# A change to a kernel

A Trainium2 kernel in raw Bass. Each change is traced through the code before it is run; then its result is given, and at the end why.

## The inputs

From the reference program:

~~~python
kernel_name = 'mk_macaron_d4_jaxref_r8_1ab274'
~~~

The reference program's inputs, by name, type and shape:

~~~text
L0_attn_x: float32 [1, 2048, 128]
L0_attn_w_qkv: float32 [128, 384]
L0_attn_w_out: float32 [128, 128]
L0_attn_pos_bias: float32 [44, 16]
L0_attn_scale_embed: float32 [44, 8]
L0_attn_if_gain: float32 [16]
L0_ffn_w_gate: float32 [352, 128]
L0_ffn_w_up: float32 [352, 128]
L0_ffn_w_down: float32 [128, 352]
L1_attn_wq: float32 [128, 128]
L1_attn_bq: float32 [128]
L1_attn_wk: float32 [128, 128]
L1_attn_bk: float32 [128]
L1_attn_wv: float32 [128, 128]
L1_attn_bv: float32 [128]
L1_attn_wo: float32 [128, 128]
L1_attn_bo: float32 [128]
L1_ffn_wqkv: float32 [2, 128, 1536]
L1_ffn_q_scale: float32 [2, 64]
L1_ffn_k_scale: float32 [2, 64]
L1_ffn_wo: float32 [2, 512, 128]
L1_ffn_ln_g: float32 [2, 128]
L1_ffn_ln_b: float32 [2, 128]
L1_ffn_w1: float32 [2, 128, 682]
L1_ffn_b1: float32 [2, 682]
L1_ffn_w2: float32 [2, 341, 128]
L1_ffn_b2: float32 [2, 128]
L2_attn_Wq: float32 [128, 128]
L2_attn_bq: float32 [128]
L2_attn_Wk: float32 [128, 128]
L2_attn_bk: float32 [128]
L2_attn_Wv: float32 [128, 128]
L2_attn_bv: float32 [128]
L2_attn_Wo: float32 [128, 128]
L2_attn_bo: float32 [128]
L2_ffn_w_router: float32 [8, 128]
L2_ffn_w1: float32 [128, 2048]
L2_ffn_w2: float32 [2048, 128]
L3_attn_Wq: float32 [128, 128]
L3_attn_bq: float32 [128]
L3_attn_Wk: float32 [128, 128]
L3_attn_bk: float32 [128]
L3_attn_Wv: float32 [128, 128]
L3_attn_bv: float32 [128]
L3_attn_Wp: float32 [128, 128]
L3_attn_bp: float32 [128]
L3_attn_rel_bias_table: float32 [32, 16]
L3_ffn_Wr: float32 [128, 8]
L3_ffn_br: float32 [8]
L3_ffn_W1: float32 [8, 128, 512]
L3_ffn_b1: float32 [8, 512]
L3_ffn_W2: float32 [8, 512, 128]
L3_ffn_b2: float32 [8, 128]
~~~

## The kernel

This version passes the check below. Parts that the changes do not touch are left out, as marked.

~~~python
from contextlib import ExitStack
import numpy as np
import concourse.bass as bass
from concourse import mybir
ALU = mybir.AluOpType
ACT = mybir.ActivationFunctionType
AXX = mybir.AxisListType.X
F32 = mybir.dt.float32
BF16 = mybir.dt.bfloat16
I32 = mybir.dt.int32
N = 2048
NT = 16
# ... lines 13 to 15 left out
NEG = -1.0e30
# ... lines 17 to 19 left out
def const_arrays():
# ... lines 21 to 41 left out
    first = np.where(k < 0, f(NEG), band).astype(f)
    c["c_band"] = np.concatenate([band, first], axis=1)
    half = np.arange(0, 64, 2, dtype=f)
    inv = (f(1) / np.power(f(10000), half / f(64))).astype(f)
    fr = np.arange(N, dtype=f)[:, None] * inv[None, :]
    base = (half + f(0.4 * 64)) / f(1.4 * 64)
# ... lines 48 to 62 left out
    copy = np.arange(128) // 8 % 4
    c["c_rep"] = np.stack([copy == 0, -1.0 * (copy >= 2), -1.0 * (copy % 2 == 1), copy > 0], 1).astype(f)
# ... lines 65 to 67 left out
    hot = np.zeros((32, 2, 384), f)
    neg = np.zeros((16, 2, 384), f)
    for y in range(383):
        for v, dl in ((0, 255 - y), (1, y - 127)):
            if dl >= 0:
                hot[bucket[dl], v, y] += 1
                hot[31, v, y] -= 1
            else:
                neg[:, v, y] = NEG
    c["c_hot"] = hot.reshape(32, 768)
    c["c_neg"] = neg.reshape(16, 768)
    return c
class Queue:
    def __init__(self, sem):
        self.sem, self.count, self.items, self.waited = sem, 0, [], {}
    def wait(self, *tokens):
        for t in tokens:
            if not t:
                continue
            if isinstance(t, list):
                self.wait(*t)
            elif self.waited.get(t[0].num, 0) < t[1]:
                self.waited[t[0].num] = t[1]
                self.items.append(lambda e, t=t: e.wait_ge(t[0], t[1]))
    def do(self, fn, *tokens):
        self.wait(*tokens)
        self.count += 1
        self.items.append(lambda e: fn(e).then_inc(self.sem, 1))
        return (self.sem, self.count)
    def now(self):
        return (self.sem, self.count) if self.count else None
    def tt(self, o, a, b, op, *w):
        return self.do(lambda e: e.tensor_tensor(o, a, b, op), *w)
# ... lines 101 to 104 left out
    def stt(self, o, a, s, b, op0, op1, *w):
        return self.do(lambda e: e.scalar_tensor_tensor(o, a, s, b, op0, op1), *w)
    def red(self, o, a, op, *w, neg=None, mag=None):
        return self.do(lambda e: e.tensor_reduce(o, a, AXX, op, negate=neg, apply_absolute_value=mag), *w)
    def copy(self, o, a, *w):
        return self.do(lambda e: e.tensor_copy(o, a), *w)
    def act(self, o, a, f, *w, bias=0.0, scale=1.0, acc=None):
        return self.do(lambda e: e.activation(o, a, f, bias=bias, scale=scale, accum_out=acc), *w)
    def fill(self, o, v, *w):
        return self.do(lambda e: e.memset(o, v), *w)
    def recip(self, o, a, *w):
        return self.do(lambda e: e.reciprocal(o, a), *w)
    def mm(self, parts, *w):
        def fn(e):
            for o, l, r, a, z in parts:
                last = e.matmul(o, l, r, start=a, stop=z, skip_group_check=True)
            return last
        return self.do(fn, *w)
# ... lines 123 to 129 left out
class DmaSem:
    def __init__(self, sem):
        self.sem, self.count = sem, 0
    def load(self, q, o, a, *w):
        q.wait(*w)
        self.count += 16
        q.items.append(lambda e: e.dma_start(o, a).then_inc(self.sem, 16))
        return (self.sem, self.count)
class Arena:
    def __init__(self, t, size):
        self.t, self.size, self.at = t, size, 0
    def f32(self, *shape, parts=128):
        n = int(np.prod(shape))
        a = self.t[0:parts, self.at:self.at + n]
        self.at += n + (n & 1)
        assert self.at <= self.size, ("arena", self.at, self.size)
        return shaped(a, shape)
    def bf16(self, *shape, parts=128):
        n = int(np.prod(shape))
        m = (n + 1) // 2
        a = self.t[0:parts, self.at:self.at + m].bitcast(BF16)
        self.at += m + (m & 1)
        assert self.at <= self.size, ("arena", self.at, self.size)
        return shaped(a[:, 0:n], shape)
# ... lines 154 to 159 left out
def bc(a, shape, *at):
    for x in at:
# ... lines 162 to 165 left out
def build(nc, I, out, scr):
    ctx = ExitStack()
    with ctx:
# ... lines 169 to 173 left out
        g.I, g.scr = I, scr
# ... lines 175 to 177 left out
        g.C = sb("C", 128 * 4 + 16 + 128)
        g.identb = ctx.enter_context(nc.sbuf_tensor("identb", [128, 128], BF16))
        g.st = shaped(sb("st", 96)[:, :], (NT, 6))
        g.mv = shaped(sb("mv", 32)[:, :], (NT, 2))
        g.rs = sb("rs", 16)
        g.half = sb("halves", 16)
        g.wr = Arena(sb("WR", 4200), 4200)
        g.ar = Arena(sb("AR", 41500), 41500)
        ps = ctx.enter_context(nc.psum_tensor("ps", [128, 4096], F32))
        g.ps = ps
# ... lines 188 to 193 stand in the diff
        g.d_x, g.d_c, g.d_w, g.d_out, g.d_scr, g.d_w2 = (
            DmaSem(sem(n)) for n in ("d_x", "d_c", "d_w", "d_out", "d_scr", "d_w2"))
        g.d_st = [DmaSem(sem("d_st%d" % i)) for i in range(2)]
        g.d_ms = [DmaSem(sem("d_ms%d" % i)) for i in range(4)]
        g.d_ps = [DmaSem(sem("d_ps%d" % i)) for i in range(4)]
        g.d_h, g.d_r, g.d_b = (DmaSem(sem(n)) for n in ("d_h", "d_r", "d_b"))
        g.t_x = g.d_x.load(S, g.X, I["L0_attn_x"])
        g.t_c = g.d_c.load(S, g.C[:, :], I["c_mats"])
        g.ident, g.anti, g.shift, g.carry = (g.C[:, 128 * i:128 * i + 128] for i in range(4))
        g.blk = g.C[:, 512:528]
        g.blk8 = g.C[:, 528:656]
        g.t_half = V.fill(g.half[:, :], -0.5)
        V.copy(g.identb[:, :], g.ident, g.t_c)
        barrier(g)
        stages = [l0_ffn, l0_attn, l0_ffn, l1_ffn, l1_attn, l1_ffn,
                  l2_ffn, l2_attn, l2_ffn, l3_ffn, l3_attn, l3_ffn]
        for stage in stages:
            g.ar.at = 0
            stage(g)
            barrier(g)
        t = g.d_out.load(S, out, g.X, g.V.now(), g.A.now(), g.G.now())
        S.wait(t, *[(d.sem, d.count) for d in [g.d_scr] + g.d_ps])
        block = ctx.enter_context(nc.Block())
        @block.vector
        def _(e):
# ... lines 219 to 221 left out
        def _(e):
# ... lines 223 to 225 left out
        def _(e):
# ... lines 227 to 229 left out
        def _(e):
# ... lines 231 to 233 left out
        def _(e):
            for f in S.items:
                f(e)
        assert max(q.count for q in (V, A, G, P, S)) < 60000
def barrier(g):
    tokens = [q.now() for q in (g.V, g.A, g.G, g.P)]
    for q in (g.V, g.A, g.G, g.P, g.S):
        q.wait(*tokens)
    g.free = [None] * 8
def statistics(g, src, c, *w):
    V, G = g.V, g.G
    ts = [V.do(lambda e, k=k: e.bn_stats(g.st[:, 4 * c + k, :], src[k]), *w) for k in range(4)]
    for k in range(4):
        t = V.do(lambda e, k=k: e.bn_aggr(g.mv[:, 4 * c + k, :], g.st[:, 4 * c + k, :]), ts[k])
    cols = slice(4 * c, 4 * c + 4)
    t = V.ts(g.rs[:, cols], g.mv[:, cols, 1], 1e-5, None, ALU.add, None, t)
    return G.tt(g.rs[:, cols], g.rs[:, cols], g.half[:, cols], ALU.pow, t, g.t_half)
def center(g, src, dst, c, t):
    return [g.V.ts(dst[k], src[k], g.mv[:, 4 * c + k, 0:1], g.rs[:, 4 * c + k:4 * c + k + 1], ALU.subtract, ALU.mult, t)
# ... lines 253 to 255 left out
def normalize(g, src, dst, *w):
# ... lines 257 to 260 left out
    def stat(c):
        return early[c] if c in early else statistics(g, four(src, c), c, *w)
    t = stat(0)
    for c in range(1, 5):
        n = stat(c) if c < 4 else None
        out += center(g, four(src, c - 1), four(dst, c - 1), c - 1, t)
        t = n
    return out
def turn(g, src, dst, ready, scale=None, bias=None, shifted=False, banks=(0, 1)):
    A, V, P = g.A, g.V, g.P
    out = []
    for c in range(4):
        b = banks[c % len(banks)]
        t = P.tr([(g.bank[b][:, 128 * k:128 * k + 128], src[:, 4 * c + k, :]) for k in range(4)],
                 g.ident, g.free[b], ready[4 * c:4 * c + 4])
        cols = slice(512 * c, 512 * c + 512)
        if shifted:
            a = A.act(dst[0:64, cols], g.bank[b][0:64, :], ACT.Copy, t)
            v = V.copy(dst[64:128, 512 * c + 1:512 * c + 513], g.bank[b][64:128, :], t)
            g.free[b] = [a, v]
            out.append([a, v])
        elif scale is not None:
            g.free[b] = A.act(dst[:, cols], g.bank[b], ACT.Identity, t, scale=scale, bias=bias)
            out.append(g.free[b])
        else:
            g.free[b] = A.act(dst[:, cols], g.bank[b], ACT.Copy, t)
            out.append(g.free[b])
    return out
def quant(g, dst, src, ng, m, *w):
    V, G = g.V, g.G
# ... lines 291 to 293 left out
    t = V.red(s, src, ALU.max, *w, mag=True)
    t1 = V.ts(r, s, (1.0 / 6.0) * (1.0 + 2.0 ** -22), 1e-12, ALU.mult, ALU.max, t)
    ts = V.ts(s, s, 1.0 / 6.0, 1e-12, ALU.mult, ALU.max, t)
    t = V.recip(r, r, t1)
    t = V.tt(a, src, bc(r, sh, 2), ALU.mult, t)
    t2 = V.stt(b, a, SPLIT, a, ALU.mult, ALU.subtract, t)
    t3 = g.A.act(c, a, ACT.Abs, t)
    t3 = V.ts(ai, c, 1.0, None, ALU.is_lt, None, t3)
    t2 = V.stt(b, a, SPLIT, b, ALU.mult, ALU.subtract, t2)
# ... lines 303 to 305 left out
def l0_ffn(g):
    V, A, G, P, S = g.V, g.A, g.G, g.P, g.S
    ar = g.ar
    if not g.l0_ready:
        g.l0_ready = True
        g.wr.at = 0
# ... lines 312 to 315 left out
        tz = V.fill(W[:, 0:768], 0.0)
# ... lines 317 to 324 left out
        for k in range(2):
            tp = P.tr([(g.bank[k][:, 128 * m:128 * m + min(128, 352 - 128 * m)], wq[0:min(128, 352 - 128 * m), 3 * k + m, :])
                       for m in range(3)], g.ident, t)
            A.act(g.wgu[:, 352 * k:352 * k + 352], g.bank[k][:, 0:352], ACT.Copy, tp)
        tp = P.tr([(g.bank[2][0:min(128, 352 - 128 * m), 128 * m:128 * m + 128],
                    W[:, 768 + 128 * m:768 + min(352, 128 * m + 128)]) for m in range(3)], g.ident)
        A.act(g.wdt[:, 0:2, :], g.bank[2][:, 0:256].rearrange("p (a b) -> p a b", a=2), ACT.Copy, tp)
        t = A.act(g.wdt[0:96, 2, :], g.bank[2][0:96, 256:384], ACT.Copy, tp)
# ... lines 333 to 336 left out
    m = [(ar.f32(88, 16), ar.f32(88, 16), ar.f32(88, 16), ar.f32(88), ar.f32(88)) for _ in range(1)]
    tn = normalize(g, g.X, g.XN, g.t_x)
    tx = []
    for c in range(4):
        x4 = g.XN[:, 4 * c:4 * c + 4, :].rearrange("p a (b k) -> p (a b) k", k=16)
        mm = [z[:, 0:32] for z in m[0]]
        t = quant(g, x4, x4, 32, mm, tn[4 * c:4 * c + 4], V.now())
# ... lines 344 to 349 left out
    def up(c):
        for k in range(4):
# ... lines 352 to 354 left out
            tg = P.mm([(g.bank[b][:, 0:352], lt, g.wgu[:, 0:352], True, True)], g.free[b], tT[c])
            tu = P.mm([(g.bank[b + 1][:, 0:352], lt, g.wgu[:, 352:704], True, True)], g.free[b + 1])
# ... lines 357 to 393 left out
def l0_attn(g):
    V, A, G, P, S = g.V, g.A, g.G, g.P, g.S
    ar = g.ar
    I = g.I
# ... lines 398 to 414 left out
    SM = ar.f32(4, NJ, 16)
    mx = ar.f32(4, 16)
    sm = ar.f32(4, 16)
    EP = ar.bf16(4, NJ, 3, 16)
# ... lines 419 to 436 left out
    tn = normalize(g, g.X, g.XN)
# ... lines 438 to 447 left out
    g.free[2] = g.free[3] = [g.free[2], g.free[3]]
# ... lines 449 to 452 left out
    def score_steps(c):
# ... lines 454 to 461 left out
        def gather(j, first, last):
            gr, b = j // 8, j // 8 % 2
# ... lines 464 to 472 left out
        for gr in range(6):
# ... lines 474 to 482 left out
    def soft_steps(c):
# ... lines 484 to 506 left out
        def split(k):
            t = G.tt(SM[:, k, :, :], SM[:, k, :, :], EP[:, k, :, 0, :], ALU.subtract, tkn[k])
            t1 = A.act(EP[:, k, :, 1, :], SM[:, k, :, :], ACT.Copy, t)
# ... lines 510 to 530 left out
    def value_steps(c):
        pair = {}
        def spread(j):
            b = 5 + j % 2
            t = P.mm([(g.bank[b], sel[:, j % 2, :], ET[:, c % 2, j // 2, :], True, True)], tet[c, j // 2],
                     g.free[b], tsel)
            s = j % NPR
            o = PAD + 512 * c - OFFS[j]
            pair[j] = V.tt(PV[s], g.bank[b], VT[:, o:o + 512], ALU.mult, t, pvf[s], tv, tq[:c + 1])
            g.free[b] = pair[j]
            if j == NJ - 1:
                etf[c % 2] = t
            if j % 2:
                pair[j] = G.tt(PV[s - 1], PV[s - 1], PV[s], ALU.add, pair[j], pair[j - 1])
                pvf[s] = pair[j]
# ... lines 546 to 571 left out
def weave(*lists):
    order = sorted((a + (b - a) * (i + 0.5) / len(x), k, i) for k, (x, a, b) in enumerate(lists) for i in range(len(x)))
    for _, k, i in order:
        lists[k][0][i]()
def l1_ffn(g):
    V, A, G, P, S = g.V, g.A, g.G, g.P, g.S
    ar = g.ar
    I = g.I
    tn = normalize(g, g.X, g.XN)
# ... lines 581 to 587 left out
    for l in range(2):
        ar.at = mark
        g.wr.at = 0
# ... lines 591 to 595 left out
        LG = g.wr.f32(2)
# ... lines 597 to 612 left out
        QK = ar.f32(3, 1024)
# ... lines 614 to 621 left out
        PB = ar.f32(3, 8, 192)
# ... lines 623 to 627 left out
        GS = ar.f32(2, 512)
# ... lines 629 to 662 left out
        def rotate(i):
# ... lines 664 to 666 left out
            for j in range(2):
                b, t, sq = tpr[i, j]
                src = g.bank[b].rearrange("p (h d) -> p h d", h=8)
# ... lines 670 to 679 left out
            t1 = G.tt(QK[:, q2, :], QK[:, q2, :], T2, ALU.add, ta)
# ... lines 681 to 694 left out
        def turn_k(i):
# ... lines 696 to 699 left out
            g.free[b] = tkt[i] = A.act(KTA[:, :, 64 + 128 * i:192 + 128 * i],
                                       g.bank[b].rearrange("p (a b) -> p a b", a=4), ACT.Copy, t)
        def place():
            return {h: g.bank[2 * (h % 2) + h // 4][:, 192 * (h // 2 % 2):192 * (h // 2 % 2) + 192] for h in range(8)}
        def scores(i):
# ... lines 705 to 708 left out
            for h in range(8):
                p = 64 * (h % 2)
                parts.append((where[h], QT[p:p + 64, i % 2, h // 2, :],
                              KTA[p:p + 64, h // 2, 128 * i:128 * i + 192], False, True))
            t = P.mm(parts, tqt[i], tkt[i], tkt.get(i - 1), last["s"], tband)
# ... lines 714 to 716 left out
            for o in range(2):
                t = V.red(nv[:, o], v[:, 2 * o:2 * o + 2], ALU.max, t, nbfree[i % 2], neg=True)
            t = V.tt(nb[:, i % 2, :], nb[:, i % 2, :], rn[:, i % 4, 0:8], ALU.mult, t, trn[i])
            tnb[i] = t
        def exps(i, heads):
            where = place()
            for h in heads:
                te[i] = A.act(PB[:, i % 3, h, :], where[h], ACT.Exp,
                              tnb[i], pbfree[i % 3], scale=rn[:, i % 4, h:h + 1], bias=nb[:, i % 2, h:h + 1],
# ... lines 726 to 733 left out
        def divide(i):
            t = V.recip(rs[:, i % 3, :], rs[:, i % 3, :], te[i])
            tp[i] = V.tt(PB[:, i % 3, :, :], PB[:, i % 3, :, :], bc(rs[:, i % 3, :], [128, 8, 192], 2), ALU.mult, t)
        def turn_weights(i, k):
            b = bank()
            t = P.tr([(g.bank[b][:, 128 * h:128 * h + 128], PB[:, i % 3, 4 * k + h, 64:192]) for h in range(4)],
                     g.ident, g.free[b], tp[i])
            g.free[b] = A.act(PT[:, 4 * k:4 * k + 4, :].rearrange("p a b -> p (a b)"), g.bank[b],
                              ACT.Copy, t, ptfree[0])
            tpt.setdefault(i, []).append(g.free[b])
            b = bank()
            t = P.tr([(g.bank[b][0:64, 128 * h:128 * h + 128], PB[:, i % 3, 4 * k + h, 0:64]) for h in range(4)],
                     g.ident, g.free[b])
            g.free[b] = V.copy(PTP[:, 4 * k:4 * k + 4, :].rearrange("p a b -> p (a b)"),
                               g.bank[b][0:64, :], t, ptfree[0])
            tpt[i].append(g.free[b])
# ... lines 750 to 754 left out
        def values(i):
# ... lines 756 to 758 left out
            for n in range(16):
                h = n // 4 * 2 + n % 2
                o = g.bank[b][64 * (h % 2):64 * (h % 2) + 64, 128 * (h // 2):128 * (h // 2) + 128]
                if n % 4 < 2:
                    parts.append((o, VS[:, i % 7, 64 * h:64 * h + 64], PT[:, h, :], True, False))
                else:
                    parts.append((o, VP[:, vp, 64 * h:64 * h + 64], PTP[:, h, :], False, True))
            t = P.mm(parts, g.free[b], tpt[i], tv[i], tv.get(i - 1), tz)
            ptfree[0] = vfree[i % 7] = vpfree[vp] = t
            g.free[b] = tot[i] = A.act(OT[:, i % 2, :, :].rearrange("p a b -> p (a b)"), g.bank[b], ACT.Copy, t,
                                       otfree[i % 2])
        def outward(i):
            b = bank()
            t = P.mm([(g.bank[b][:, 0:128], OT[:, i % 2, k, :], WO[:, k, :], k == 0, k == 3) for k in range(4)],
# ... lines 773 to 775 left out
        def shift(c):
            own = XF[:, 4 * c:4 * c + 4, :]
            to = [txo[i] for i in range(4 * c, 4 * c + 4)]
            txc[c] = G.copy(XC[:, c, :], XF[:, 4 * c + 3, 64:128], to)
            t1 = G.copy(H2[:, c % 2, :, 0:64], own[:, :, 0:64], to, h2free[c % 2])
# ... lines 781 to 784 left out
            if c:
                parts.append((o[:, 0, :], g.carry, XC[:, c - 1, :], False, True))
            tm = P.mm(parts, to, g.free[b], txc.get(c - 1))
            g.free[b] = t = A.act(H2[:, c % 2, :, 64:128], o, ACT.Copy, tm, h2free[c % 2])
            tb2[c] = G.tt(own, own, bc(B2, [128, 4, 128], 1), ALU.add, tm, txc[c], t1, tw)
            four = [H2[:, c % 2, k, :] for k in range(4)]
            th2[c] = center(g, four, four, c, statistics(g, four, c, t, t1))
        def turn_h(c):
# ... lines 793 to 796 left out
            g.free[b] = txt[c] = A.act(g.XT[:, 512 * c:512 * c + 512], g.bank[b], ACT.Identity, t, scale=LG[:, 0:1],
                                       bias=LG[:, 1:2])
        def up(c):
            tht[c] = []
            rh = g.XT[:, 512 * c:512 * c + 512]
            for m in range(3):
                r, n = min(128, 341 - 128 * m), (3 * c + m) % 2
                b1, b0 = bank(), bank()
                t1 = P.mm([(g.bank[b1][0:r, :], W1[:, 341 + 128 * m:341 + 128 * m + r], rh, True, True)], txt[c],
                          g.free[b1])
                t0 = P.mm([(g.bank[b0][0:r, :], W1[:, 128 * m:128 * m + r], rh, True, True)], g.free[b0])
                t1 = A.act(GS[0:r, n, :], g.bank[b1][0:r, :], ACT.Gelu, t1, gsfree[n], bias=B1[0:r, 3 + m:4 + m])
                g.free[b1] = t1
                t = V.stt(HT[0:r, c % 2, m, :], g.bank[b0][0:r, :], B1[0:r, m:m + 1], GS[0:r, n, :],
                          ALU.add, ALU.mult, t0, t1, htfree[c % 2])
                g.free[b0] = gsfree[n] = t
                tht[c].append(t)
        def down(c):
# ... lines 815 to 818 left out
            for k in range(4):
                for m in range(3):
                    r = min(128, 341 - 128 * m)
                    parts.append((g.bank[b][:, 128 * k:128 * k + 128], HT[0:r, c % 2, m, 128 * k:128 * k + 128],
                                  W2[0:r, m, :], m == 0, m == 2))
            htfree[c % 2] = t = P.mm(parts, tht[c], g.free[b])
            xs = XF[:, 4 * c:4 * c + 4, :].rearrange("p a b -> p (a b)")
            g.free[b] = t = V.tt(xs, g.bank[b], xs, ALU.add, t, tb2[c])
            if l == 1:
                txn[c] = V.stt(g.X[:, 4 * c:4 * c + 4, :], XF[:, 4 * c:4 * c + 4, :], 0.5,
# ... lines 829 to 831 left out
        order = ((proj_q, 0), (proj_k, 0), (rotate, 0), (scores, 3), (proj_v, 0), (divide, 4), (turn_k, 2),
# ... lines 833 to 835 left out
        for i in range(NT + 10):
            if i + 1 < NT:
                scale_rotation(i + 1)
            for step, lag in order:
# ... lines 840 to 846 left out
def attn8(g, pre, names, scale, causal):
    V, A, G, P, S = g.V, g.A, g.G, g.P, g.S
    ar = g.ar
    I = g.I
    W = ar.f32(6 if causal else 4, 128)
    bqk = ar.f32(4 if causal else 2)
    bvb = ar.f32(2, 128)
    MK = ar.f32(4)
# ... lines 855 to 857 left out
    g.d_w.load(S, MK, I["c_rep"])
    tw = g.d_w.load(S, bvb, I[pre + "bvo"])
    slots = 2 if causal else 4
    RC = ar.f32(2, 2048)
    REP = ar.f32(4, 128)
    QK = ar.f32(2, slots, 2048)
    MQK = ar.bf16(2, slots, 2048)
    HI = ar.bf16(4, 512)
    VV = ar.f32(NT, 16, 9)
    AO = g.XN
    MX = ar.f32(2, 4, 4, 4)
    MN = ar.f32(2, 4, 128)
    OT = ar.f32(2, 512)
# ... lines 871 to 926 stand in the diff
        cols = slice(512 * c, 512 * c + 512)
        t = P.mm([(g.bank[b], W[:, k, :], g.XT[:, cols], True, True)], g.free[b], tT[c], tw)
        if not causal:
            g.free[b] = trc[c, k] = A.act(RC[:, k, cols], g.bank[b], ACT.Identity, t, bias=bqk[:, k:k + 1])
            return
        t2 = P.mm([(g.bank[b + 1], W[:, 4 + k, :], g.XT[:, cols], True, True)], g.free[b + 1])
        g.free[b] = t = V.stt(RC[:, k, cols], g.bank[b], bqk[:, k:k + 1], ROT[:, 0, cols], ALU.add, ALU.mult, t, trot)
        g.free[b + 1] = t2 = V.stt(F2[:, k, :], g.bank[b + 1], bqk[:, 2 + k:3 + k], ROT[:, 1, cols], ALU.add, ALU.mult,
                                   t2, f2f[k])
        trc[c, k] = f2f[k] = G.tt(RC[:, k, cols], RC[:, k, cols], F2[:, k, :], ALU.add, t, t2)
    tsp = {}
    hif = [None] * 4
    nhi = [0]
    skf = [None] * slots
    def spread(gr, c, k, b):
        s, x = gr % slots, nhi[0] % 4
        nhi[0] += 1
        cols = slice(512 * c, 512 * c + 512)
        t = P.mm([(g.bank[b], REP[:, gr, :], RC[:, k, cols], True, True)], g.free[b], trc[c, k], trep)
        if k:
            A.act(QK[:, 1, s, cols], g.bank[b], ACT.Identity, t, tw, skf[s], scale=MK[:, 0:1], bias=MK[:, 3:4])
# ... lines 948 to 955 stand in the diff
        t = P.mm([(g.bank[b][:, 0:128], g.XT[:, 128 * i:128 * i + 128], W[:, 2, :], True, True)], g.free[b], tT[i // 4])
        g.free[b] = V.tt(VV[:, i, :, 0:8], g.bank[b][:, 0:128].rearrange("p (h d) -> p h d", h=16),
                         bvb[:, 0, :].rearrange("p (h d) -> p h d", h=16), ALU.add, t, tw, tov)
        tvv.append(g.free[b])
    O = 4
    stages = [(gr, qc) for gr in range(4) for qc in range(4)]
    last_kt = [4 * qc + 3 if causal else NT - 1 for gr, qc in stages]
    mxf, mnf, otf = ([None] * 2 for _ in range(3))
    pbf = [None] * 4
    tm, te, tot, tmx = {}, {}, {}, {}
    ring = [0]
    def spare():
        b = 5 + ring[0] % 3
        ring[0] += 1
        return b
    def keys_of(n, st):
# ... lines 972 to 977 stand in the diff
        w = min(512, keys_of(n, st) - 512 * kc)
        lo, hi = max(128 * (i - 1), 512 * kc), min(128 * (i + 1), 512 * kc + w)
        near = causal and hi > lo
        out = []
        for h in (2 * half, 2 * half + 1):
            b = spare()
            t = P.mm([(g.bank[b][:, 0:w], MQK[32 * h:32 * h + 32, 0, s, 128 * i:128 * i + 128],
                       MQK[32 * h:32 * h + 32, 1, s, 512 * kc:512 * kc + w], True, not near)],
                     g.free[b], tsp[gr, qc, 0], [tsp[gr, c, 1] for c in range((512 * kc + w + 511) // 512)])
            bias = (g.bank[b][:, lo - 512 * kc:hi - 512 * kc], antib,
                    HBB[:, 3, 4 * gr + h, lo - 128 * (i - 1):hi - 128 * (i - 1)], False, True) if near else None
            out.append((n, h, st, kc, w, b, bias, t))
        return out
    def max_near(units):
        parts = [u[6] for u in units if u[6]]
        if parts:
            P.mm(parts, thb)
    def max_reduce(units, t=None):
        for n, h, st, kc, w, b, _, own in units:
            g.free[b] = V.red(MX[:, n % 2, h, st, kc:kc + 1], g.bank[b][:, 0:w], ALU.max, t or own, mxf[n % 2])
    def max_close(n):
        q, nk = n % 2, (stages[n][1] + 1 if causal else 4)
        o = MN[:, q, :, 8:128:32].rearrange("p i h -> p h i")
        tmx[n] = mxf[q] = V.red(o, MX[:, q, :, :, 0:nk], ALU.max, V.now(), mnf[q], tmn, neg=True)
    def max_rows(n):
        gr, qc = stages[n]
        q, s, b = n % 2, gr % slots, spare()
        mnf[q] = P.tr([(g.bank[b][:, 128 * i:128 * i + 128], MN[:, q, i, :]) for i in range(4)], g.ident, tmx[n], g.free[b])
        x = QK[:, 0, s, 512 * qc:512 * qc + 512]
        g.free[b] = tm[n] = V.tt(x, x, g.bank[b], ALU.add, mnf[q], tsp[gr, qc, 0])
    def score_pair(n, kt, u):
        gr, qc = stages[n]
        s, lo, b = gr % slots, low(n, kt), 2 * u
        near = []
        a, z = max(128 * kt, 512 * qc), min(128 * kt + 256, 512 * qc + 512)
        parts = []
        for k in range(2):
            h = 2 * u + k
            parts.append((g.bank[b + k][:, lo:512], QK[32 * h:32 * h + 9, 1, s, 128 * kt:128 * kt + 128],
                          QK[32 * h:32 * h + 9, 0, s, 512 * qc + lo:512 * qc + 512], True, not (causal and z > a)))
            if causal and z > a:
                near += [(g.bank[b + k][:, a - 512 * qc:z - 512 * qc], antib,
                          HBB[:, m, 4 * gr + h, a - 128 * kt:z - 128 * kt], False, m == 2) for m in range(3)]
        return P.mm(parts, g.free[b], g.free[b + 1], tm[n], tsp[gr, kt // 4, 1]), near
    def exp_pair(n, kt, u, t):
        b, x, lo = 2 * u, (2 * kt + u) % 4, low(n, kt)
        src = g.ps[:, 512 * b:512 * b + 1024].rearrange("p (a b) -> p a b", a=2)[:, :, lo:512]
        dst = PB[:, x, :].rearrange("p (a b) -> p a b", a=2)[:, :, lo:512]
        te[n, kt, u] = g.free[b] = g.free[b + 1] = A.act(dst, src, ACT.Exp, t, pbf[x], thb, scale=scale)
    def value_step(n, kt):
        gr, lo = stages[n][0], low(n, kt)
        x = 2 * kt % 4
        parts = [(g.bank[O][32 * h:32 * h + 9, lo:512], VV[:, kt, 4 * gr + h, :],
                  PB[:, x + h // 2, 512 * (h % 2) + lo:512 * (h % 2) + 512], kt == 0, kt == last_kt[n])
                 for h in range(4)]
        t = P.mm(parts, te[n, kt, 0], te[n, kt, 1], g.free[O] if kt == 0 else None, tvv, tov)
        pbf[x] = pbf[x + 1] = t
        if kt == last_kt[n]:
            q = n % 2
            if stages[n][1] == 3:
                skf[gr % slots] = t
            g.free[O] = tot[n] = A.act(OT[:, q, :], g.bank[O], ACT.Copy, t, otf[q])
    def finish(n):
        gr, qc = stages[n]
        q, b = n % 2, spare()
# ... lines 1043 to 1047 left out
        g.free[b] = V.tt(AO[:, 4 * qc:4 * qc + 4, 32 * gr:32 * gr + 32].rearrange("p i (h d) -> p i h d", h=4),
                         v[:, :, :, 0:8], bc(RD[:, q, :, :], [128, 4, 4, 8], 3), ALU.mult, t)
    steps = [(n, kt) for n in range(16) for kt in range(last_kt[n] + 1)]
    area = [(512 - low(n, kt)) / 512.0 for n, kt in steps]
    begin, at = {}, 0.0
    for (n, kt), a in zip(steps, area):
        begin.setdefault(n, at)
        at += a
    units = [(n, st, kc) for n in range(16) for st in range(4) for kc in range((keys_of(n, st) + 511) // 512)]
    full, cum = {}, 0.0
    upto = []
    for n, st, kc in units:
        cum += min(512, keys_of(n, st) - 512 * kc) / 512.0
        upto.append(cum)
# ... lines 1062 to 1064 left out
    def target(p):
        need = [(begin[n] - MARGIN, full[n]) for n in range(16)]
        x = full[15]
        for (p0, f0), (p1, f1) in zip(need, need[1:]):
            if p < p1:
                x = f0 + max(0.0, (p - p0) / (p1 - p0)) * (f1 - f0)
                break
        return max(x, min(p + lead, full[0] + 1.5 * p)) + 1e-6
    done = [0, 0]
    rows_due, fin_due = [], []
    def next_pairs(half, limit, most):
        out = []
        while done[half] < len(units) and upto[done[half]] <= limit and len(out) < most:
            n, st, kc = units[done[half]]
            out += [(n, half, st, kc)]
            done[half] += 1
        return out
    def closed():
        k = min(done)
        n = units[k][0] if k < len(units) else 16
# ... lines 1085 to 1140 stand in the diff
            if pk == last_kt[pn]:
# ... lines 1142 to 1149 stand in the diff
        finish(fin_due.pop(0))
    finish(15)
    tao = [V.now()] * NT
    tb = G.tt(g.X, g.X, bc(bvb[:, 1, :], [128, NT, 128], 1), ALU.add, tw, tn)
    tT = turn(g, AO, g.XT, tao)
    for c in range(4):
        b = 2 + c % 2
        t = P.mm([(g.bank[b][:, 128 * k:128 * k + 128], g.XT[:, 512 * c + 128 * k:512 * c + 128 * k + 128], W[:, 3, :],
                   True, True) for k in range(4)], tT[c], g.free[b])
        xs = g.X[:, 4 * c:4 * c + 4, :].rearrange("p a b -> p (a b)")
        g.free[b] = V.tt(xs, g.bank[b], xs, ALU.add, t, tb)
# ... lines 1161 to 1165 left out
def l2_attn(g):
    V, A, G, P, S = g.V, g.A, g.G, g.P, g.S
    ar = g.ar
    I = g.I
# ... lines 1170 to 1179 left out
    KV = ar.f32(2, 256)
# ... lines 1181 to 1185 left out
    tn = normalize(g, g.X, g.XN)
    tT = turn(g, g.XN, g.XT, tn)
    to = G.fill(VO[:, :, 128:130], 1.0)
    tq = []
    for c in range(4):
        b = 2 + c % 2
        t = P.mm([(g.bank[b], W[:, 0, :], g.XT[:, 512 * c:512 * c + 512], True, True)], tT[c], g.free[b], tw)
        g.free[b] = A.act(QT[:, 512 * c:512 * c + 512], g.bank[b], ACT.Relu, t, bias=bq[:, 0:1])
        tq.append(g.free[b])
    kvf = [None, None]
    tk = []
    for i in range(NT):
        b = 4 + i % 2
        t = P.mm([(g.bank[b][:, 0:256], g.XT[:, 128 * i:128 * i + 128],
                   W[:, 1:3, :].rearrange("p a b -> p (a b)"), True, True)], g.free[b], tT[i // 4])
        t1 = V.tt(KV[:, i % 2, 0:128], g.bank[b][:, 0:128], bb[:, 0, :], ALU.add, t, kvf[i % 2])
        t2 = V.tt(VO[:, i, 0:128], g.bank[b][:, 128:256], bb[:, 1, :], ALU.add)
        g.free[b] = t2
        for k in range(2):
            t = V.ts(KS[:, i, k, :], KV[:, i % 2, 0:128], 0.0, sc[:, i, k:k + 1], ALU.max, ALU.mult, t1)
        kvf[i % 2] = t
        tk += [t, t2]
    for k in range(2):
        t = P.mm([(g.bank[6 + k][:, 0:129], KS[:, i, k, :], VO[:, i, 0:129], i == 0, i == NT - 1) for i in range(NT)],
# ... lines 1210 to 1214 left out
    for i in range(NT):
        b = 2 + i % 2
        q = i % 2
        t = P.mm([(g.bank[b][:, 0:288], QT[:, 128 * i:128 * i + 128], R4.rearrange("p a b -> p (a b)"), True, True)],
                 g.free[b], tq, tr4)
        t = V.ts(T1[:, q, :], g.bank[b][:, 0:144], sc[:, i, 0:1], None, ALU.mult, None, t, tf[q])
        t = V.stt(T3[:, q, :], g.bank[b][:, 144:288], sc[:, i, 1:2], T1[:, q, :], ALU.mult, ALU.add, t)
        g.free[b] = t
# ... lines 1223 to 1225 left out
                 bc(T3[:, q, 128:144], [128, 16, 8], 2), ALU.mult, t, tT)
        tf[q] = t
        tao.append(t)
    tb = G.tt(g.X, g.X, bc(bb[:, 2, :], [128, NT, 128], 1), ALU.add, tn, tw)
    g.P.wait(tk)
    tT = turn(g, g.XN, g.XT, tao)
    for c in range(4):
        b = 4 + c % 2
        t = P.mm([(g.bank[b][:, 128 * k:128 * k + 128], g.XT[:, 512 * c + 128 * k:512 * c + 128 * k + 128], W[:, 3, :],
                   True, True) for k in range(4)], tT[c], g.free[b])
# ... lines 1236 to 1241 stand in the diff
    I = g.I
    pre = "L2f_" if top2 else "L3f_"
    W1 = ar.f32(8, nf * 128)
    W2 = ar.f32(8, nf, 128)
    WR = ar.f32(8)
    BR = ar.f32(8)
    LT = ar.f32(2, 8, 8)
    g.d_w.load(S, WR, I[pre + "wr"])
    g.d_w.load(S, BR, I[pre + "br"]) if not top2 else None
    tw = g.d_w.load(S, LT, I["c_lt"])
    if not top2:
        B1 = ar.f32(8, nf)
        B2 = ar.f32(128, parts=8)
# ... lines 1255 to 1260 stand in the diff
    HT = ar.f32(nf, 2048)
    L = ar.f32(NT, 8)
    L2 = ar.f32(NT, 8)
# ... lines 1264 to 1269 stand in the diff
             tT, tw, g.free[2])
    lg = g.bank[2][:, 0:128].rearrange("p (i e) -> p i e", e=8)
    if top2:
        t = V.copy(L, lg, t)
    else:
        t = V.tt(L, lg, bc(BR, [128, NT, 8], 1), ALU.add, t, tw)
    g.free[2] = t
    s8, s88 = [128, NT, 8], [128, NT, 8, 8]
    t = V.red(m, L, ALU.max, t)
    t = V.tt(L, L, bc(m, s8, 2), ALU.subtract, t)
# ... lines 1280 to 1293 left out
    if top2:
        t = V.stt(L2, L2, 1.5, L, ALU.is_lt, ALU.mult, tr)
        t = V.red(m, L2, ALU.add, t)
        t = V.recip(m, m, t)
        t = V.ts(m, m, 0.5, None, ALU.mult, None, t)
        tg = V.tt(L2, L2, bc(m, s8, 2), ALU.mult, t)
    else:
        t = V.tt(BE, BE, bc(LT[:, 1, :, :].rearrange("p a b -> p (a b)"), [128, NT, 64], 1), ALU.add, tr)
        for i in range(NT):
            t2 = V.tt(tm[:, i], be[:, i], pj[:, i], ALU.mult, t)
        t2 = V.red(BE[:, :, 0:8], TM.rearrange("p i (e j) -> p i e j", e=8), ALU.add, t2, t)
        t3 = V.ts(BE[:, :, 8:16], L2, 0.5, None, ALU.is_lt, None, t)
        t = V.ts(BE[:, :, 0:8], BE[:, :, 0:8], 0.8, None, ALU.is_lt, None, t2)
        t = V.tt(BE[:, :, 0:8], BE[:, :, 0:8], BE[:, :, 8:16], ALU.max, t, t3)
        t = V.tt(L2, BE[:, :, 0:8], L, ALU.mult, t)
        tg = V.ts(L2, L2, 0.5, None, ALU.mult, None, t)
    hf = {}
    n = 0
    txs = [None] * NT
    for e in range(8):
        for c in range(4):
            th = []
            for m1 in range(nf):
                b = n % 4
                n += 1
                t = P.mm([(g.bank[b], W1[:, e, 128 * m1:128 * m1 + 128], g.XT[:, 512 * c:512 * c + 512], True, True)],
                         g.free[b], tw2)
                o = HT[:, m1, 512 * c:512 * c + 512]
                if top2:
                    t = A.act(o, g.bank[b], ACT.Gelu, t, hf.get((m1, c)))
                elif m1 % 2 or e == 0:
                    t = A.act(o, g.bank[b], ACT.Relu, t, hf.get((m1, c)), bias=B1[:, e, m1:m1 + 1])
# ... lines 1326 to 1328 left out
                th.append(t)
# ... lines 1330 to 1334 left out
    if not top2:
        for c in range(4):
# ... lines 1337 to 1339 left out
            g.free[b] = A.act(GT[:, 512 * c:512 * c + 512], g.bank[b][0:8, :], ACT.Copy, t)
            t = g.free[b]
            b = 6 + c % 2
            t = P.mm([(g.bank[b][:, 128 * k:128 * k + 128], GT[:, 512 * c + 128 * k:512 * c + 128 * k + 128], B2,
# ... lines 1344 to 1347 left out
def moe_down(g, what, HT, W2, L2, nf, hf, tg, txs):
# ... lines 1349 to 1351 left out
    for k in range(4):
        for m1 in range(nf):
            parts.append((g.bank[b][:, 128 * k:128 * k + 128], HT[:, m1, 512 * c + 128 * k:512 * c + 128 * k + 128],
                          W2[:, e, m1, :], m1 == 0, m1 == nf - 1))
    t = g.P.mm(parts, th, g.free[b])
    for m1 in range(nf):
        hf[(m1, c)] = t
    for k in range(4):
        i = 4 * c + k
        txs[i] = g.V.stt(g.X[:, i, :], g.bank[b][:, 128 * k:128 * k + 128], L2[:, i, e:e + 1], g.X[:, i, :],
                         ALU.mult, ALU.add, t, tg, txs[i])
    g.free[b] = txs[4 * c + 3]
# ... lines 1364 to 1369 left out
def lay_out(x):
# ... lines 1371 to 1374 left out
    for k in ("L0_attn_w_qkv", "L0_attn_w_out", "L0_ffn_w_gate", "L0_ffn_w_up", "L0_ffn_w_down",
              "L1_ffn_wqkv", "L1_ffn_wo", "L1_ffn_w1", "L1_ffn_w2", "L3_attn_rel_bias_table"):
# ... lines 1377 to 1393 left out
    for pre, src, names, tr in (("L1a_", "L1_attn_", ("wq", "wk", "wv", "wo"), True),
                                ("L3a_", "L3_attn_", ("Wq", "Wk", "Wv", "Wp"), False),
                                ("L2a_", "L2_attn_", ("Wq", "Wk", "Wv", "Wo"), True)):
        for d, n in zip(("wq", "wk", "wv", "wo"), names):
            w = a[src + n]
            o[pre + d] = np.ascontiguousarray(w.T) if tr else w
            if src == "L3_attn_" and d in ("wq", "wk"):
                o[pre + d + "r"] = np.ascontiguousarray(w[:, half8])
        bo = a[src + ("bp" if src == "L3_attn_" else "bo")]
        if pre == "L2a_":
            o[pre + "bq"] = np.ascontiguousarray(np.stack([a[src + "bq"], a[src + "bq"]], 1))
            o[pre + "bb"] = rep(np.stack([a[src + "bk"], a[src + "bv"], bo], 0))
        else:
            b4 = [a[src + "bq"], a[src + "bk"]]
            if src == "L3_attn_":
                b4 += [v[half8] for v in b4]
            o[pre + "bqk"] = np.ascontiguousarray(np.stack(b4, 1))
            o[pre + "bvo"] = rep(np.stack([a[src + "bv"], bo], 0))
# ... lines 1412 to 1422 left out
def program(nc, arrays):
    named, I = {}, {}
    for name, v in arrays.items():
        named["in_" + name] = v
        I[name] = nc.dram_tensor("in_" + name, v.shape, mybir.dt.from_np(v.dtype), kind="ExternalInput").ap()
    out = nc.dram_tensor("out_0", (128, NT, 128), F32, kind="ExternalOutput").ap()
    scr = {"parts": nc.dram_tensor("scr_parts", (2, 3, 128, 2048), BF16, kind="Internal").ap(),
           "bias": nc.dram_tensor("scr_bias", (16, 768), F32, kind="Internal").ap()}
    build(nc, I, out, scr)
# ... lines 1432 to 1440 left out
~~~

## The check

Each version is built for the chip and then run in the instruction-level simulator with its race detector on. The run must end, and the outputs must be finite and agree with the reference within bounds. A version can fail by a data race, a semaphore race, a deadlock, NaN or inf, wrong values, a read of memory that it has not written, or a refusal by the build. The simulator fills memory that was never written with NaN and refuses most reads of bytes that still belong to an earlier tile. The race detector takes semaphore waits and drains, with what follows from them, as order. Queue order serves between TensorE's matmuls and transposes, except in the row-tile case below; on another engine it does not order a compute instruction's write after an earlier compute instruction's read, whatever the distance. It also counts as data races, when nothing orders them, two engines on one PSUM bank and 32-partition quadrant, reads included; two matmuls from different row tiles of one tiling mode into one bank and quadrant; and two Pool instructions in which different Q7 cores both read or both write the same 16 partitions, the cores being counted from each operand's start partition. A wait on an engine's compute instruction covers its earlier compute instructions. Most reads of SBUF or PSUM bytes last written under another tensor's name are refused, padding included.

## Change 1, to the kernel above

~~~diff
--- before.py
+++ after.py
@@ -188,6 +188,7 @@
         g.bank = [ps[:, 512 * b:512 * b + 512] for b in range(8)]
         g.free = [None] * 8
         g.early = {}
+        g.near_bias = None
         V, A, G, P, S = (Queue(sem(n)) for n in ("s_dve", "s_act", "s_pool", "s_pe", "s_sp"))
         g.V, g.A, g.G, g.P, g.S = V, A, G, P, S
         g.l0_ready = False
@@ -871,56 +872,24 @@
     RD = ar.f32(2, 4, 4)
     thb = None
     if causal:
-        HBB = ar.bf16(4, 16, 256)
+        HBB, thb = g.near_bias
         antib = ar.bf16(128)
         V.copy(antib, g.anti)
         F2 = ar.f32(2, 512)
-        HB = ar.f32(16, 256)
+        f2f = [None, None]
         g.wr.at = 0
         ROT = g.wr.f32(2, 2048)
         trot = g.d_r.load(S, ROT, I["c_rot8"])
-    PB = HB.rearrange("p a b -> p (a b)").rearrange("p (a b) -> p a b", a=4) if causal else ar.f32(4, 1024)
+    PB = ar.f32(4, 1024)
+    assert not causal or ar.at <= 41500 - 8192
     tmn = G.fill(MN.rearrange("p a b c -> p (a b c)"), 0.0)
     trep = None
     for gr in range(4):
         one = g.ident[:, 32 * gr:32 * gr + 32].rearrange("p (h d) -> p h d", h=4)
         trep = G.copy(REP[:, gr, :].rearrange("p (h n d) -> p h n d", h=4, n=4), bc(one, [128, 4, 4, 8], 2))
-    tov = G.fill(VV[:, :, :, 8:9], 1.0) if not causal else None
+    tov = G.fill(VV[:, :, :, 8:9], 1.0)
     tn = normalize(g, g.X, g.XN)
     tT = turn(g, g.XN, g.XT, tn)
-    if causal:
-        xn = VV.rearrange("p a b c -> p (a b c)")
-        hot, neg, tab = xn[0:32, 0:768], xn[0:16, 768:1536], xn[0:32, 1536:1552]
-        g.d_b.load(S, hot, I["c_hot"])
-        g.d_b.load(S, neg, I["c_neg"])
-        t = g.d_b.load(S, tab, I["L3_attn_rel_bias_table"])
-        t0 = P.mm([(g.bank[6][0:16, 0:384], tab, hot[:, 0:384], True, True)], t, g.free[6])
-        t1 = P.mm([(g.bank[7][0:16, 0:384], tab, hot[:, 384:768], True, True)], g.free[7])
-        t0 = V.tt(neg[:, 0:384], neg[:, 0:384], g.bank[6][0:16, 0:384], ALU.add, t0)
-        t1 = V.tt(neg[:, 384:768], neg[:, 384:768], g.bank[7][0:16, 0:384], ALU.add, t1)
-        g.free[6], g.free[7] = t0, t1
-        t = g.d_scr.load(S, g.scr["bias"], neg, t0, t1)
-        S.wait(t)
-        tov = G.fill(VV[:, :, :, 8:9], 1.0, t)
-        src = g.scr["bias"]
-        def load_bias(v, t):
-            for h in range(16):
-                ap = bass.AP(src.tensor, src.offset + h * 768 + v * 384, [[1, 128], [1, 256]])
-                tl = g.d_h.load(S, HB[:, h, :], ap, t)
-            return tl
-        tl = load_bias(0, None)
-        f2f = [None, None]
-    def bias_part(n):
-        nonlocal thb, tl
-        if n == 0:
-            thb = A.act(HBB[:, 3, :, :], HB, ACT.Copy, tl)
-            tl = load_bias(1, thb)
-        elif n == 1:
-            tl = A.act(HBB[:, 0, :, :], HB, ACT.Copy, tl)
-            tl = V.tt(HB, HB, HBB[:, 0, :, :], ALU.subtract, tl)
-        else:
-            tl = A.act(HBB[:, 1, :, :], HB, ACT.Copy, tl)
-            thb = V.tt(HBB[:, 2, :, :], HB, HBB[:, 1, :, :], ALU.subtract, tl)
     trc = {}
     def compact(c, k):
         b = 2 * k
@@ -948,8 +917,11 @@
         else:
             A.act(QK[:, 0, s, cols], g.bank[b], ACT.Copy, t, tw, skf[s], scale=MK[:, 0:1])
         t = A.act(HI[:, x, :], g.bank[b], ACT.Copy, hif[x])
-        g.free[b] = hif[x] = tsp[gr, c, k] = V.stt(MQK[:, k, s, cols], HI[:, x, :], MK[:, 1 + k:2 + k], g.bank[b],
-                                                   ALU.mult, ALU.add, t)
+        return gr, c, k, b, x, t
+    def spread_low(gr, c, k, b, x, t):
+        s = gr % slots
+        g.free[b] = hif[x] = tsp[gr, c, k] = V.stt(MQK[:, k, s, 512 * c:512 * c + 512], HI[:, x, :], MK[:, 1 + k:2 + k],
+                                                   g.bank[b], ALU.mult, ALU.add, t)
     tvv = []
     def project_v(i):
         b = 5 + i % 3
@@ -972,6 +944,10 @@
         return 128 * (4 * stages[n][1] + st + 1) if causal else N
     def low(n, kt):
         return max(0, 128 * (kt - 4 * stages[n][1])) if causal else 0
+    def is_near(n, half, st, kc):
+        i = 4 * stages[n][1] + st
+        w = min(512, keys_of(n, st) - 512 * kc)
+        return causal and min(128 * (i + 1), 512 * kc + w) > max(128 * (i - 1), 512 * kc)
     def max_pair(n, half, st, kc):
         gr, qc = stages[n]
         s, i = gr % slots, 4 * qc + st
@@ -1085,56 +1061,80 @@
         while len(tmx) < n:
             rows_due.append(len(tmx))
             max_close(len(tmx))
-    extra = []
+    def step_products(n, kt, goal):
+        pairs = [next_pairs(half, goal, 3) for half in (1, 0)]
+        order = [p[i] for i in range(3) for p in pairs if i < len(p)]
+        first = max_pair(*order[0]) if order else []
+        t0, near0 = score_pair(n, kt, 0)
+        t1, near1 = score_pair(n, kt, 1)
+        rest = order[1:]
+        late = any(u[6] for u in first)
+        if not late:
+            max_reduce(first)
+            while rest and not is_near(*rest[0]):
+                max_reduce(max_pair(*rest.pop(0)))
+        else:
+            max_near(first)
+            tn = P.now()
+        if near0:
+            t0 = P.mm(near0, thb)
+            t1 = P.mm(near1, thb)
+        if late:
+            max_reduce(first, tn)
+        exp_pair(n, kt, 0, t0)
+        exp_pair(n, kt, 1, t1)
+        for x in rest:
+            pair = max_pair(*x)
+            max_near(pair)
+            max_reduce(pair, P.now())
+    extra, half_done = [], []
     V.fill(g.bank[O], 0.0, g.free[O])
     g.free[O] = V.now()
-    for c in range(4):
-        for k in range(2):
-            compact(c, k)
-        if causal and c < 3:
-            bias_part(c)
+    for c in range(5):
         if c >= 1:
-            spread(0, c - 1, 0, 1 if not causal else 5)
-            spread(0, c - 1, 1, 3 if not causal else 6)
-    spread(0, 3, 0, 1 if not causal else 5)
-    spread(0, 3, 1, 3 if not causal else 6)
+            for k in range(2):
+                half_done.append(spread(0, c - 1, k, 5 + k))
+        if c < 4:
+            for k in range(2):
+                compact(c, k)
+        while half_done:
+            spread_low(*half_done.pop(0))
     for i in range(NT):
         project_v(i)
     todo = [(gr, c, k) for gr in range(1, slots) for c in range(4) for k in (1, 0)]
     ne = 0
     goal = target(0.0)
-    while upto[done[1]] <= goal:
+    while todo or half_done or upto[done[1]] <= goal:
+        was, half_done = half_done, []
+        for _ in range(2 if len(todo) > 8 else 1):
+            if todo:
+                half_done.append(spread(*todo.pop(0), ne % 4))
+                ne += 1
         for half in (0, 1):
             for x in next_pairs(half, goal, 1):
                 u = max_pair(*x)
                 max_near(u)
                 max_reduce(u, P.now())
-        closed()
+        for x in was:
+            spread_low(*x)
         if rows_due:
             max_rows(rows_due.pop(0))
-        if todo:
-            spread(*todo.pop(0), ne % 4)
-            ne += 1
-    while todo:
-        spread(*todo.pop(0), ne % 4)
-        ne += 1
+        closed()
+    while rows_due:
+        max_rows(rows_due.pop(0))
     p = 0.0
     for j, (n, kt) in enumerate(steps):
-        goal = target(p + area[j])
-        for u in range(2):
-            t, near = score_pair(n, kt, u)
-            for x in next_pairs(1 - u, goal, 3):
-                pair = max_pair(*x)
-                max_near(pair)
-                max_reduce(pair, P.now() if causal else None)
-            if near:
-                P.mm(near, thb)
-            exp_pair(n, kt, u, P.now() if causal else t)
+        step_products(n, kt, target(p + area[j]))
+        for x in half_done:
+            spread_low(*x)
+        half_done = []
         if rows_due:
             max_rows(rows_due.pop(0))
         closed()
         if fin_due:
             finish(fin_due.pop(0))
+        elif extra:
+            half_done.append(spread(*extra.pop(0), spare()))
         if j >= 1:
             pn, pk = steps[j - 1]
             value_step(pn, pk)
@@ -1142,8 +1142,6 @@
                 fin_due.append(pn)
                 if slots == 2 and stages[pn][1] == 3 and stages[pn][0] + 2 < 4:
                     extra += [(stages[pn][0] + 2, c, k) for c in range(4) for k in (1, 0)]
-        if extra and j % 2:
-            spread(*extra.pop(0), spare())
         p += area[j]
     value_step(*steps[-1])
     if fin_due:
@@ -1236,6 +1234,37 @@
         xs = g.X[:, 4 * c:4 * c + 4, :].rearrange("p a b -> p (a b)")
         g.free[b] = V.tt(xs, g.bank[b], xs, ALU.add, t, tb)
         settled(g, c, g.free[b])
+def near_bias(g):
+    V, G, P, S = g.V, g.G, g.P, g.S
+    top = Arena(g.ar.t, 41500)
+    top.at = 41500 - 8192 - 4096 - 1552
+    xn = top.f32(1552)
+    HB = top.f32(16, 256)
+    HBB = top.bf16(4, 16, 256)
+    hot, neg, tab = xn[0:32, 0:768], xn[0:16, 768:1536], xn[0:32, 1536:1552]
+    g.d_b.load(S, hot, g.I["c_hot"])
+    g.d_b.load(S, neg, g.I["c_neg"])
+    t = g.d_b.load(S, tab, g.I["L3_attn_rel_bias_table"])
+    def rest():
+        t0 = P.mm([(g.bank[6][0:16, 0:384], tab, hot[:, 0:384], True, True)], t, g.free[6])
+        t1 = P.mm([(g.bank[7][0:16, 0:384], tab, hot[:, 384:768], True, True)], g.free[7])
+        t0 = V.tt(neg[:, 0:384], neg[:, 0:384], g.bank[6][0:16, 0:384], ALU.add, t0)
+        t1 = V.tt(neg[:, 384:768], neg[:, 384:768], g.bank[7][0:16, 0:384], ALU.add, t1)
+        g.free[6], g.free[7] = t0, t1
+        tn = g.d_scr.load(S, g.scr["bias"], neg, t0, t1)
+        S.wait(tn)
+        src = g.scr["bias"]
+        def load_bias(v, t):
+            for h in range(16):
+                ap = bass.AP(src.tensor, src.offset + h * 768 + v * 384, [[1, 128], [1, 256]])
+                tl = g.d_h.load(S, HB[:, h, :], ap, t)
+            return tl
+        tl = G.copy(HBB[:, 3, :, :], HB, load_bias(0, None))
+        tl = G.copy(HBB[:, 0, :, :], HB, load_bias(1, tl))
+        tl = G.tt(HB, HB, HBB[:, 0, :, :], ALU.subtract, tl)
+        tl = G.copy(HBB[:, 1, :, :], HB, tl)
+        g.near_bias = HBB, G.tt(HBB[:, 2, :, :], HB, HBB[:, 1, :, :], ALU.subtract, tl)
+    return rest
 def moe(g, nf, top2):
     V, A, G, P, S = g.V, g.A, g.G, g.P, g.S
     ar = g.ar
@@ -1255,6 +1284,7 @@
         GT = ar.f32(2048, parts=8)
         g.d_w.load(S, B1, I[pre + "b1"])
         tw = g.d_w.load(S, B2, I[pre + "b2"])
+        bias_steps = [] if g.near_bias else near_bias(g)
     for e in range(8):
         g.d_w2.load(S, W1[:, e, :], I[pre + "w1"][:, e, :])
         tw2 = g.d_w2.load(S, W2[:, e, :, :], I[pre + "w2"][:, e, :, :])
@@ -1264,6 +1294,8 @@
     m = ar.f32(NT)
     BE = ar.f32(NT, 64)
     TM = ar.f32(NT, 64)
+    if not top2 and bias_steps:
+        bias_steps()
     tn = normalize(g, g.X, g.XN)
     tT = turn(g, g.XN, g.XT, tn)
     t = P.mm([(g.bank[2][:, 8 * i:8 * i + 8], g.XT[:, 128 * i:128 * i + 128], WR, True, True) for i in range(NT)],
~~~

### Trace

1. Hunks in order.
- `g.near_bias = None` is added in build.
- attn8: `HBB, thb = g.near_bias`; HB goes; `PB = ar.f32(4, 1024)` gets its own bytes, with an assert; `tov` is now unconditional; the bias block and `bias_part` are removed.
- `spread` is split: PSUM bank b and HI slot x are released only in `spread_low`, which writes MQK.
- `is_near` is added.
- The main loop: `step_products`, `half_done`, a prologue over `range(5)` on banks 5 and 6, a new warm-up loop, and the `extra` spreads moved to `elif extra:` with `spare()`.
- `near_bias(g)` is added: AR top, banks 6 and 7, semaphores d_b, d_scr, d_h, splitting on Pool. moe calls it when not top2.

2. Space of the arena top. `top.at` = 41500-8192-4096-1552 = 27660. So xn is 27660..29212, HB 29212..33308, and HBB (16384 bf16, 8192 words) 33308..41500. This fits exactly.
In attn8 with causal the sizes are 768+4+256+4+4096+512+8192+4096+1024+2304+128+1024+1024+32+64+1024+4096 = 28648 words, below the asserted 33308. Lines 855 to 857 are hidden, with a margin of 4660 words.
In moe nf is not printed. With nf = 4 the sum is about 21056 words, below 27660; nf = 6 would overlap. The calling line is left out, so this stays open without deciding.

3. Order inside `near_bias`. The d_b loads finish at one full count before P reads. V adds into `neg`, and S stores after t0 and t1, with `S.wait(tn)` before the reads back. `load_bias(0, None)` raises d_h by 256, and Pool waits for that full count. `load_bias(1, tl)` overwrites HB only after the Pool copy of HBB[3]. The three further Pool instructions each wait for the previous token, which also covers HB being updated in place. All operands are in SBUF, as Pool requires, and each starts at partition 0, so each core meets its own partitions. The d_b loads stand earlier on S, so no cycle arises: S waits on V, V on P, P on d_b. Closed.
HBB is written under AR's name and read under it in the next stage; `barrier(g)` and `thb` order that. The second l3_ffn finds `g.near_bias` set and skips the work; with top2, `not top2 and` keeps the unset name from being read. Closed.

4. Prologue of attn8. At c = 0 only compact runs, on banks 0 to 3. At c = 1 spread(0,0,0,5) and spread(0,0,1,6) take HI slots 0 and 1, compact(1, k) uses banks 0 to 3, then `spread_low` runs twice. At c = 4 it is spread(0,3,k) and then the lows. `trc[c - 1, k]` exists each time. No bank 5 or 6 is reused before its release. Closed.

5. Warm-up loop. Spreads use banks `ne % 4` and HI slots `nhi[0] % 4`. Non-causal: 24 entries, two per trip. Trip 0 takes banks 0,1; trip 1 takes 2,3 before trip 0's lows; trip 2 takes 0,1 after them. At most four are open, in distinct banks and HI slots. When the rate falls to one, consecutive numbers remain distinct. The max products there use `spare()`, banks 5 to 7, disjoint from 0 to 3. Closed.
Rows: `closed()` follows the pop, and `while rows_due` drains afterwards, so `tm[0]` exists at the first step. Closed.

6. `step_products` and the ring of three. `max_pair` takes two spare banks. Does a second pair reuse a bank before its reduction? In the not-late branch `max_reduce(first)` comes before the next `max_pair`. In the late branch `max_reduce(first, tn)` comes before `for x in rest`. Between its own pairs the ring is released in time.

7. The deferred `extra` spread in the same ring. In the main loop the order is:
`step_products(...)`
`for x in half_done: spread_low(*x)`
`half_done.append(spread(*extra.pop(0), spare()))`
So a spread opened at the end of step j holds bank b, one of 5 to 7, through all of `step_products` of step j+1. Its `g.free[b]` is assigned only in `spread_low`. Can `step_products` come round to b first?

By hand: a causal group has 4+8+12+16 = 40 steps. Group 0 ends at j = 39; `value_step` at j = 40 fills `extra` with eight entries for group 2. At j = 41 `fin_due` takes precedence. At j = 42 the first spread runs. Let `spare()` give 5; any start is equivalent. No `spare()` call follows in that step, since `value_step` uses bank O = 4.
At j = 43, if `order` has two entries, the first `max_pair` takes banks 6 and 7. The second takes 5 and 6. Its matmul to bank 5 waits for `g.free[5]`, which is still the token from before the spread.

8. Are there two entries? `pairs = [next_pairs(half, goal, 3) for half in (1, 0)]` draws the same units for each half, so one newly allowed unit gives an order of length 2. Group 1 has 4+8+12+16 = 40 max units, and their areas sum to 2.5+6.5+10.5+14.5 = 34, the same as its steps. `target` grows throughout, from one (begin, full) point to the next, so over the roughly ten steps in which the eight extras are issued new units must be allowed. MARGIN and lead, partly hidden, only shift which units these are. If a particular step has none, a later one does.

9. Could other waits order that matmul after the spread's readers? The readers of bank b are `A.act(QK...)`, `A.act(HI[:, x, :], g.bank[b], ...)` and later `V.stt(..., g.bank[b], ...)` in `spread_low`.
P in step j+1 waits in `score_pair` on `g.free[0..3]`, the exps of step j, which were queued on A before the spread's acts. It also waits on `tm` and `tsp` of older work. `max_pair` waits for V reductions that do not depend on those acts. `value_step` of step j waits on still older exps. The exps of step j+1 sit behind the acts on A, but no matmul of that step waits for them. In the late branch the second pair is issued after them in program text only, which P does not wait for.
So P writes bank b while the Activation reads of it are unordered. The Trainium skill's PSUM page says two engines on one bank and quadrant at once is a collision, and that the guard must go by bank and quadrant.
In addition `V.stt` in `spread_low` comes after the V reduction of the new scores, so it reads scores instead of the projection, giving wrong MQK for group 2.

10. Remaining places. HI slot x: one extra spread is open at a time, fine. Slot reuse: `skf[s]` is waited by the QK act ahead of the HI act, and the V write follows that, fine. Non-causal attention has four slots, so `extra` stays empty and l1_attn does not meet the fault. `tsp` for group 2 is complete long before stage 8 at j = 80.

11. Weighing. The bank fault is in the issued waits, so it does not need an unlucky schedule. The detector should report the unordered P write against the A read of a spare bank, ahead of any comparison of values. The wrong MQK is a second effect of the same cause, and the hidden nf is a lesser doubt. The forecast is a data race in l3_attn.

Verdict before the run: it fails with a data race (chance of passing: 6 in 100).

### Result

The version failed with a data race.

~~~text
PsumBankConflict: PSUM bank conflict (core 0): Activation READ(ps) and the earlier PE WRITE(ps) both use PSUM bank 6, partitions 0-31, and nothing orders them: the earlier instruction is PE instruction #11424 and engine Activation is only synchronized with PE instructions through #11413.
Prior Instruction I-32771 :  PE Matmult out=[dt.float32@ps_set+3072:[[4096, 128], [1, 512]]] in=[dt.bfloat16@AR_set+33808:[[83000, 32], [1, 512]], dt.bfloat16@AR_set+31248:[[83000, 32], [1, 128]]] start_tensor_calc=True stop_tensor_calc=True tile_size=(32, 128) tile_position=(0, 0)  update:S[s_pe]++1
Current Instruction I-14785 : ACT Activation wait:S[s_pe]>=4481 out=[dt.float32@AR_set+5640:[[41500, 128], [1, 512]]] in=[dt.float32@ps_set+3072:[[4096, 128], [1, 512]], 0, dt.float32@AR_set+1028:[[41500, 128], [1, 1]], 0] func=ActivationFunctionType.Copy  update:S[s_act]++1
~~~

## Trying a fix

Steps 7 and 9 found it: `ps_set+3072` is bank 6, PE #11424 is a `max_pair` matmul, and Activation I-14785, synchronized only through #11413, is the deferred spread's copy into `HI`. The bank must be released before any later `spare()` user, so `spread_low` belongs directly behind that `spread`.

~~~diff
--- before.py
+++ after.py
@@ -1126,7 +1126,4 @@
     for j, (n, kt) in enumerate(steps):
         step_products(n, kt, target(p + area[j]))
-        for x in half_done:
-            spread_low(*x)
-        half_done = []
         if rows_due:
             max_rows(rows_due.pop(0))
@@ -1135,5 +1132,5 @@
             finish(fin_due.pop(0))
         elif extra:
-            half_done.append(spread(*extra.pop(0), spare()))
+            spread_low(*spread(*extra.pop(0), spare()))
         if j >= 1:
             pn, pk = steps[j - 1]
~~~

`g.free[b]` now names the `V.stt` that follows both Activation reads before another `spare()` is called, so the next matmul into that bank waits for all readers. The warm-up loop ends with `half_done` empty, so no entry is lost, and its deferral stays on banks 0 to 3. Every token exists before its wait, so no deadlock comes in. The left-out lines and a fault in later groups hidden by the first one are what remains; they weigh little. Chance of passing: 86 in 100.

The patched version passed the check.

The pass confirms that order for the `extra` spreads cures the race; nothing ran on a chip. One reading is false: "copy into `HI`". I-14785 writes float32 at AR+5640 with the scale at AR+1028, so it is the `QK` copy with `MK`. Given up is the main loop's deferral of `spread_low` past the next `step_products`; the prologue and warm-up keep theirs, and the removed loop had nothing left to do.

## Why change 1 failed

The Trainium skill's PSUM page gives the rule that the message applies: two engines on one bank and quadrant need an order between them. Before the change `spread` assigned `g.free[b]` itself, with the V.stt token that also covers the Activation reads, ahead of any further `spare()`. A chip is harmed too: a collision is possible, and V.stt, queued behind the reduction of the new scores, would read scores (not run).

The trace in hindsight. Steps 7 to 9 decided it, including the three-bank ring and the stale `g.free[b]`, and they hold. The result settles the condition in steps 7 and 8: a step with two pairs did occur. The reported clash involves the second extra spread, where step 7 worked with the first. The addresses also confirm the sizes in step 2 up to `QK`. The sum for `nf` there rested on an unprinted value; the patched version keeps the same arena top, and its pass shows no refusal or harmful overlap there. The wrong MQK of step 9 was never reached in the failing run; the patched version does not have it, since `spread_low` now follows `spread` directly.

To carry over. When a change splits a producer so that a bank's release is recorded later, count every allocation from the same ring between the two halves; when the ring comes round, a stale release token orders the next user only after the bank's earlier use, not after the readers that the deferred half has yet to record.
